# A change to a kernel

A Trainium2 kernel in raw Bass. Each change is traced through the code before it is run; then its result is given, and at the end why.

## The inputs

From the reference program:

~~~python
kernel_name = 'mk_macaron_d1_jaxref_r2_87d737'
~~~

The reference program's inputs, by name, type and shape:

~~~text
L0_attn_x: float32 [2, 4096, 512]
L0_attn_Wq: float32 [512, 512]
L0_attn_Wk: float32 [512, 512]
L0_attn_Wv: float32 [512, 512]
L0_attn_Wo: float32 [512, 512]
L0_attn_bo: float32 [512]
L0_ffn_attn_mask: bool [2048, 2048]
L0_ffn_Wg: float32 [512, 16]
L0_ffn_Wq: float32 [16, 512, 64]
L0_ffn_bq: float32 [16, 64]
L0_ffn_Wkv: float32 [16, 512, 128]
L0_ffn_bkv: float32 [16, 128]
L0_ffn_Wo: float32 [16, 64, 512]
L0_ffn_bo: float32 [512]
L0_ffn_ln_g: float32 [512]
L0_ffn_ln_b: float32 [512]
~~~

## The kernel

This version passes the check below. Parts that the changes do not touch are left out, as marked.

~~~python
from contextlib import ExitStack
import concourse.bass as bass
from concourse import mybir
P = 128
BATCH, LEN, E = 2, 4096, 512
H, D = 16, 32
QUADS = P // D
GROUPS = E // P
C = 128
CHUNKS = LEN // C
DA = D + 1
TOK = BATCH * C
# ... lines 13 to 33 left out
class Signal:
    def __init__(self, sem, per, by=1, base=0):
        self.sem, self.per, self.by, self.base = sem, per, by, base
    def upto(self, i, k=0):
        return self.sem, self.at(i, k)
    def at(self, i, k=0):
        return i * (self.per * self.by) + (self.base + self.by * (k + 1))
def build(nc, x, Wq, Wk, Wv, Wo, attn_bo, ln_g, ln_b, out):
    with ExitStack() as ctx:
        def sb(name, shape, dt=F32):
            return ctx.enter_context(nc.sbuf_tensor(name, shape, dt))
        def ps(name, shape=(P, E), dt=F32):
            return ctx.enter_context(nc.psum_tensor(name, list(shape), dt))
        def sem(name):
            return ctx.enter_context(nc.semaphore(name))
        def sig(name, per, by=1, base=0):
            return Signal(sem(name), per, by, base)
# ... lines 51 to 53 left out
        gain = sb("gain", [P, E])
        shift = sb("shift", [P, E])
        obias = sb("obias", [P, E])
# ... lines 57 to 59 left out
        wT = [sb(f"wT{m}", [P, 2, GROUPS, E], F16) for m in range(4)]
# ... lines 61 to 70 left out
        out_scale = sb("out_scale", [P, 1])
        X = sb("X", [P, 2, BATCH, E])
        X1 = sb("X1", [P, BATCH, E])
        X1BO = sb("X1BO", [P, 2, BATCH, E])
        XH = sb("XH", [P, BATCH, 2, E], F16)
# ... lines 76 to 85 left out
        rstd2 = sb("rstd2", [P, BATCH])
# ... lines 87 to 90 left out
        PHI = sb("PHI", [P, 4, E])
# ... lines 92 to 96 left out
        AM = sb("AM", [P, 4, E])
        A = sb("A", [P, BATCH, 2, GROUPS, E], F16)
# ... lines 99 to 107 left out
        ATTN = sb("ATTN", [P, BATCH, 2, E], F16)
        AT = sb("AT", [P, BATCH, 2, E], F16)
        X2 = sb("X2", [P, BATCH, E])
        Y = sb("Y", [P, BATCH, E])
# ... lines 112 to 114 left out
        TP = [ps(f"TP{i}") for i in range(2)]
        PJ2 = ps("PJ", (P, 2, E))
        PJ = [PJ2[:, i] for i in range(2)]
        SC = [ps(f"SC{i}") for i in range(2)]
        AV2 = ps("AV", (P, 2, E))
# ... lines 120 to 140 left out
        stat0_raw, stat0_done = sig("stat0_raw", 2), sig("stat0_done", 2)
        stat1_raw, stat1_done = sig("stat1_raw", 2), sig("stat1_done", 2)
        stat2_raw, stat2_done = sig("stat2_raw", 2), sig("stat2_done", 2)
        var0_done, var1_done, var2_done = sig("var0_done", 1), sig("var1_done", 1), sig("var2_done", 1)
        neg_mean_done, offset1_done = sig("neg_mean_done", 1), sig("offset1_done", 1)
        rstd0_done, rstd1_done, rstd2_done = sig("rstd0_done", 1), sig("rstd1_done", 1), sig("rstd2_done", 1)
        x1bo_done = sig("x1bo_done", 1)
        g0_done, g2_done = sig("g0_done", 2), sig("g2_done", 2)
        x_gained, x1_done, xn_done = sig("x_gained", 2), sig("x1_done", 2), sig("xn_done", 2)
        x_hi, x_lo = sig("x_hi", 2), sig("x_lo", 2)
        q_filled, q_exp, q_relu = sig("q_filled", 2), sig("q_exp", 2), sig("q_relu", 2)
        q_phi, q_hi, q_lo, q_spread = sig("q_phi", 2), sig("q_hi", 2), sig("q_lo", 2), sig("q_spread", 2)
        k_filled, k_exp, k_relu = sig("k_filled", 2), sig("k_exp", 2), sig("k_relu", 2)
        k_phi, k_hi, k_lo, k_spread = sig("k_phi", 2), sig("k_hi", 2), sig("k_lo", 2), sig("k_spread", 2)
        v_filled, v_hi, v_lo = sig("v_filled", 2), sig("v_hi", 2), sig("v_lo", 2)
        x_turned = [sig(f"x_turned{b}", 1, 16) for b in range(BATCH)]
        q_turned = [sig(f"q_turned{b}", 1, 16) for b in range(BATCH)]
        k_turned = [sig(f"k_turned{b}", 1, 16) for b in range(BATCH)]
        attn_turned = [sig(f"attn_turned{b}", 1, 16) for b in range(BATCH)]
        sc_filled, sc_masked = sig("sc_filled", 8), sig("sc_masked", 4)
        sc_copied, sc_cut = sig("sc_copied", 4), sig("sc_cut", 4)
        a_hi, a_lo = sig("a_hi", 8), sig("a_lo", 8)
        a_lo_last = sig("a_lo_last", 4)
        av_filled, den_done, rden_done, attn_done = (sig("av_filled", 4), sig("den_done", 2),
                                                     sig("rden_done", 2), sig("attn_done", 2))
        st_filled = sig("st_filled", 4)
        s_added, s_hi, s_lo = sig("s_added", 2), sig("s_hi", 2), sig("s_lo", 2)
        attn_hi, attn_lo = sig("attn_hi", 2), sig("attn_lo", 2)
        out_filled, x2_done = sig("out_filled", 2), sig("x2_done", 2)
# ... lines 170 to 176 stand in the diff
        NORMS = AV2[:, 0]
        spare = [SC[0], SC[1], AV2[:, 1]]
        W_BANKS = PJ + [spare[k % 3] for k in range(4 * GROUPS - 2)]
        W_REUSE = len(PJ + spare)
        class Step:
            def __init__(self, t, r):
                self.t, self.r = t, r
                self.number = isinstance(t, int)
            def chunk(self, ahead):
                return self.t * 2 + (self.r + ahead)
            def parity(self, ahead):
                return (self.r + ahead) % 2
            def pair(self, ahead, by):
                return self.t * by + ((self.r + ahead) // 2 + 1) * by
            def has(self, ahead):
                return not self.number or 0 <= self.chunk(ahead) < steps
            def before(self):
                if self.number and self.chunk(0) == -1:
                    return Step(0, steps + 2)
                return Step(self.t, self.r - 1)
        def run(eng, body):
            for s in range(1, 4):
                body(Step(0, s))
            with eng.Fori(2, steps // 2 - 2) as t:
                body(Step(t, 0))
                body(Step(t, 1))
            for s in range(steps - 4, steps - 2):
                body(Step(0, s))
        def pair_wait(eng, sems, st, ahead, by):
            eng.wait_ge(sems[st.parity(ahead)], st.pair(ahead, by))
        passed = {e: sem(f"passed_{e}") for e in ("sp", "pool", "dve", "act")}
# ... lines 208 to 211 left out
        def _(sp):
            def load_x(i):
                sp.dma_start(X[:, i], x[:, i * C:(i + 1) * C, :].rearrange("b p e -> p b e")).then_inc(x_loaded[i], 16)
            load_x(0)
            sp.dma_start(gain[:], ln_g.rearrange("(a n) -> a n", a=1).to_broadcast([P, E])).then_inc(gain_loaded, 16)
            sp.dma_start(shift[:], ln_b.rearrange("(a n) -> a n", a=1).to_broadcast([P, E])).then_inc(shift_loaded, 16)
            def load_w(j):
                m = W_ORDER[j]
                sp.dma_start(wnat[m], weights[m].rearrange("(c p) e -> p c e", p=P)).then_inc(w_loaded[m], 16)
            def load_bias():
                sp.dma_start(obias[:], attn_bo.rearrange("(a n) -> a n", a=1).to_broadcast([P, E])).then_inc(obias_loaded, 16)
# ... lines 223 to 226 left out
            def ops(st):
                s, n, f, back = st.chunk(0), st.chunk(1), st.chunk(2), st.chunk(-1)
                PROJECT, ATTEND, FRONT, FINISH = st.has(1), st.has(0), st.has(2), st.has(-1)
                class Ops:
                    def turn_x(b):
                        if not FRONT:
                            return
                        if PROJECT:
                            sp.wait_ge(*v_filled.upto(n, b))
                            stand(sp, "sp")
                        sp.wait_ge(*x_lo.upto(f, b))
                        stand(sp, "sp")
                        sp.dma_start_transpose(XT[:, :, :, b * C:(b + 1) * C].rearrange("p f c t -> p (f c) t"),
                                               XH[:, b].rearrange("p f e -> p (f e)")).then_inc(x_turned[b].sem, 16)
                    def turn_k(b):
                        if not PROJECT:
                            return
                        if FINISH:
                            sp.wait_ge(*sc_filled.upto(back, 4 * b + 3))
                            stand(sp, "sp")
                        sp.wait_ge(*k_lo.upto(n, b))
                        stand(sp, "sp")
                        sp.wait_ge(*k_spread.upto(n, b))
                        stand(sp, "sp")
                        sp.dma_start_transpose(KS[st.parity(1)][:, :, b * C:(b + 1) * C],
                                               KN[st.parity(1)][:, b].rearrange("p h s d -> p (h s d)")).then_inc(k_turned[b].sem, 16)
                    def turn_q(b):
                        if not PROJECT:
                            return
                        if FINISH:
                            sp.wait_ge(*av_filled.upto(back, 2 * b + 1))
                            stand(sp, "sp")
                        else:
                            sp.wait_ge(wT_hi, (4 if ATTEND else 3) * GROUPS)
                        sp.wait_ge(*q_lo.upto(n, b))
                        stand(sp, "sp")
                        sp.wait_ge(*q_spread.upto(n, b))
                        stand(sp, "sp")
                        sp.dma_start_transpose(QS[st.parity(1)][:, :, b * C:(b + 1) * C],
                                               QN[:, b].rearrange("p h s d -> p (h s d)")).then_inc(q_turned[b].sem, 16)
                    def turn_attn(b):
                        if not ATTEND:
                            return
                        if FINISH:
                            sp.wait_ge(*out_filled.upto(back, b))
                            stand(sp, "sp")
                        sp.wait_ge(*attn_lo.upto(s, b))
                        stand(sp, "sp")
# ... lines 275 to 282 stand in the diff
                prev.turn_q(0)
                prev.turn_attn(0)
                prev.turn_q(1)
                prev.turn_attn(1)
                prev.turn_x(0)
                prev.turn_x(1)
                prev.turn_k(1)
                now.turn_k(0)
            def opening():
                early, first, second = ops(Step(0, -2)), ops(Step(0, -1)), ops(Step(0, 0))
# ... lines 293 to 296 left out
                first.turn_k(0)
                first.turn_q(0)
                first.turn_x(0)
                first.turn_x(1)
                first.turn_q(1)
                first.turn_k(1)
                second.turn_k(0)
# ... lines 304 to 310 stand in the diff
                fourth.turn_x(0)
                fourth.turn_x(1)
                fourth.turn_q(1)
                fourth.turn_k(1)
                third.turn_k(0)
                third.turn_q(0)
                third.turn_k(1)
                third.turn_q(1)
                third.turn_attn(0)
                third.turn_attn(1)
                second.turn_attn(0)
# ... lines 322 to 327 stand in the diff
        def _(pool):
            g = nc.gpsimd
            count = [0]
            def link(ins):
                count[0] += 1
                ins.then_inc(pool_step, 1)
                pool.wait_ge(pool_step, count[0])
# ... lines 335 to 346 left out
            def ops(st):
                s, n, f, back = st.chunk(0), st.chunk(1), st.chunk(2), st.chunk(-1)
                PROJECT, ATTEND, FRONT, FINISH = st.has(1), st.has(0), st.has(2), st.has(-1)
                class Ops:
                    def x1_bias():
                        if not PROJECT:
                            return
                        if not ATTEND:
                            pool.wait_ge(obias_loaded, 16)
                        pool.wait_ge(*x1_done.upto(n, 1))
                        if FINISH:
                            pool.wait_ge(*x2_done.upto(back, 1))
                        g.tensor_tensor(X1BO[:, st.parity(1)], X1[:],
                                        obias[:].unsqueeze(1).to_broadcast([P, BATCH, E]), ALU.add).then_inc(x1bo_done.sem, 1)
                    def rstd0_of_x():
# ... lines 362 to 367 left out
                        g.tensor_scalar(var0[:], stat0[:, :, 1], 1.0 + EPS, EPS * EPS, ALU.mult, ALU.add).then_inc(var0_done.sem, 1)
                        pool.wait_ge(*var0_done.upto(f))
                        g.tensor_tensor(rstd0[:], var0[:], neg_half[:], ALU.pow).then_inc(rstd0_done.sem, 1)
                    def rstd1_of_x1():
# ... lines 372 to 378 left out
                        g.tensor_scalar(var1[:], stat1[:, :, 1], 1.0, EPS, ALU.mult, ALU.add).then_inc(var1_done.sem, 1)
                        g.tensor_tensor(neg_mean[:], stat1[:, :, 0], minus_one[:], ALU.mult).then_inc(neg_mean_done.sem, 1)
# ... lines 381 to 384 left out
                        g.tensor_tensor(offset1[:], neg_mean[:], rstd1[:], ALU.mult).then_inc(offset1_done.sem, 1)
                    def rstd2_of_x2():
                        if not FINISH:
                            return
                        if st.has(-2):
                            pool.wait_ge(*g2_done.upto(st.chunk(-2), 1))
                        pool.wait_ge(*stat2_done.upto(back, 1))
                        stand(pool, "pool")
                        g.tensor_scalar(var2[:], stat2[:, :, 1], 1.0 + EPS, EPS * EPS, ALU.mult, ALU.add).then_inc(var2_done.sem, 1)
                        pool.wait_ge(*var2_done.upto(back))
# ... lines 395 to 402 stand in the diff
                            pool.wait_ge(*g2_done.upto(st.chunk(-2), 1))
                        else:
                            pool.wait_ge(*u_scaled.upto(0, b))
                        pool.wait_ge(*stat2_done.upto(back, b))
                        g.tensor_scalar(var2[:, b:b + 1], stat2[:, b, 1:2], 1.0 + EPS, EPS * EPS, ALU.mult, ALU.add).then_inc(var2_tile.sem, 1)
# ... lines 408 to 416 stand in the diff
                        k = b * GROUPS + hg
                        pool.wait_ge(*sc_copied.upto(s, k // 2))
                        stand(pool, "pool")
                        am = AM[:, k % 4].rearrange("p (h q) -> p h q", h=QUADS)
                        g.affine_select(out=am, in_=am, compare_op=ALU.is_ge, fill=0.0, base=0,
                                        pattern=[[0, QUADS], [1, C]], channel_multiplier=-1).then_inc(sc_cut.sem, 1)
                    def split_a(b, hg):
                        if not ATTEND:
# ... lines 425 to 430 left out
                    def spread_k(b):
# ... lines 432 to 435 left out
                        hi = KN[st.parity(1)][:, b]
# ... lines 437 to 443 left out
                    def split_s(b):
                        if not (ATTEND and PROJECT):
# ... lines 446 to 451 left out
            def body(st):
                now, prev = ops(st), ops(st.before())
# ... lines 454 to 475 left out
            def opening():
                early, first, second = ops(Step(0, -2)), ops(Step(0, -1)), ops(Step(0, 0))
# ... lines 478 to 499 left out
            def closing():
                fourth, third, second, last = ops(Step(0, steps - 3)), ops(Step(0, steps - 2)), ops(Step(0, steps - 1)), ops(Step(0, steps))
# ... lines 502 to 526 left out
                third.split_a(1, 3)
                third.spread_q(1)
                second.split_a(0, 0)
                third.split_s(0)
                second.split_a(0, 2)
                third.split_s(1)
# ... lines 533 to 538 stand in the diff
                second.rstd2_of_tile(1)
                second.sum_y(0)
# ... lines 541 to 547 stand in the diff
        def _(act):
            a = nc.scalar
            act.wait_ge(consts_done, 1)
            a.activation(spark[:], low_rows[:], ACT.Exp)
            def square(j):
                m = W_ORDER[j]
                act.wait_ge(w_loaded[m], 16)
# ... lines 555 to 557 left out
            def w_half(j, c):
# ... lines 559 to 561 left out
                a.activation(wT[m][:, HI, c], W_BANKS[k][:], ACT.Copy, scale=w_scale[:, m:m + 1]).then_inc(wT_hi, 1)
            def ops(st):
                s, n, f, back = st.chunk(0), st.chunk(1), st.chunk(2), st.chunk(-1)
                PROJECT, ATTEND, FRONT, FINISH = st.has(1), st.has(0), st.has(2), st.has(-1)
                class Ops:
                    def next_x():
                        if not st.has(4) or (st.number and st.chunk(4) < 2):
                            return
                        act.wait_ge(*x_gained.upto(f, 1))
                        stand(act, "act")
                        start = st.chunk(4) * C
                        a.dma_start(X[:, st.parity(4)], x[:, bass.ds(start, C), :].rearrange("b p e -> p b e")).then_inc(x_loaded[st.parity(4)], 16)
                    def store_y():
                        if not FINISH:
                            return
                        act.wait_ge(*y_done.upto(back, 1))
                        stand(act, "act")
# ... lines 579 to 590 stand in the diff
                        act.wait_ge(*rstd0_done.upto(f))
                        if not PROJECT:
                            act.wait_ge(gain_scaled, 1)
                        else:
                            act.wait_ge(*x_lo.upto(n, b))
                        a.activation(TP[b][:], gain[:], ACT.Identity, bias=1.0, scale=rstd0[:, b:b + 1]).then_inc(g0_done.sem, 1)
                    def back_scale(b):
# ... lines 598 to 604 left out
                        a.activation(TP[b][:], gain[:], ACT.Identity, bias=1.0, scale=rstd2[:, b:b + 1]).then_inc(g2_done.sem, 1)
                    def normalise(b):
# ... lines 607 to 609 left out
                        if ATTEND:
                            act.wait_ge(*attn_lo.upto(s, b))
                        a.activation(TP[b][:], X1[:, b], ACT.Identity, bias=offset1[:, b:b + 1],
                                     scale=rstd1[:, b:b + 1]).then_inc(xn_done.sem, 1)
                    def x_half(b):
# ... lines 615 to 619 left out
                        a.activation(XH[:, b, HI], TP[b][:], ACT.Copy, scale=X_UP).then_inc(x_hi.sem, 1)
                    def exp_relu_k(b):
# ... lines 622 to 624 left out
                        if not ATTEND:
# ... lines 626 to 628 left out
                        a.activation(PHI[:, b], PJ[b], ACT.Exp, scale=inv_scale[:, 1:2]).then_inc(k_exp.sem, 1)
                        a.activation(PJ[b], PJ[b], ACT.Relu, scale=inv_scale[:, 1:2]).then_inc(k_relu.sem, 1)
                    def exp_relu_q(b):
# ... lines 632 to 634 left out
                        if not ATTEND:
# ... lines 636 to 638 left out
                        a.activation(PHI[:, 2 + b], PJ[b], ACT.Exp, scale=inv_scale[:, 0:1]).then_inc(q_exp.sem, 1)
                        a.activation(PJ[b], PJ[b], ACT.Relu, scale=inv_scale[:, 0:1]).then_inc(q_relu.sem, 1)
                    def q_half(b):
# ... lines 642 to 644 left out
                        if ATTEND:
                            act.wait_ge(*q_turned[b].upto(s))
                        a.activation(QN[:, b, :, Q_HI:Q_LO], PJ[b].rearrange("p (h d) -> p h d", d=D).unsqueeze(2).to_broadcast([P, H, Q_LO - Q_HI, D]),
                                     ACT.Copy, scale=f_scale[:, 0:1]).then_inc(q_hi.sem, 1)
                    def k_half(b):
# ... lines 650 to 654 left out
                        a.activation(KN[st.parity(1)][:, b, :, K_HI], PHI[:, b].rearrange("p (h d) -> p h d", d=D),
                                     ACT.Copy, scale=f_scale[:, 1:2]).then_inc(k_hi.sem, 1)
                    def copy_scores(b, hg):
                        if not (ATTEND and PROJECT):
# ... lines 659 to 665 left out
                        a.activation(AM[:, k % 4], SC[hg % 2][:], ACT.Copy, scale=SUM_DOWN).then_inc(sc_copied.sem, 1)
                    def split_a(b, hg):
                        if not ATTEND:
# ... lines 669 to 676 left out
                        a.activation(A[:, b, HI, hg], AM[:, k % 4], ACT.Copy).then_inc(a_hi.sem, 1)
                    def v_half(b):
# ... lines 679 to 684 left out
                        a.activation(VN[st.parity(1)][:, b, HI, :, 0:D], PJ[b].rearrange("p (h d) -> p h d", h=H),
                                     ACT.Copy, scale=V_SCALE).then_inc(v_hi.sem, 1)
                    def sums(b):
                        if not ATTEND:
# ... lines 689 to 694 left out
                    def attn_half(b):
                        if not ATTEND:
# ... lines 697 to 700 left out
                        a.activation(ATTN[:, b, HI], (TP if PROJECT else SC)[b][:], ACT.Copy, scale=ATTN_UP).then_inc(attn_hi.sem, 1)
                    def s_half(b):
                        if not (ATTEND and PROJECT):
# ... lines 704 to 707 left out
                        a.activation(SC_HI[:, b], S[:, b], ACT.Copy, scale=low_rows[:, 0:1]).then_inc(s_hi.sem, 1)
                return Ops
            def body(st):
                now, prev = ops(st), ops(st.before())
# ... lines 712 to 733 left out
                prev.store_y()
# ... lines 735 to 749 left out
            def opening():
                early, first, second = ops(Step(0, -2)), ops(Step(0, -1)), ops(Step(0, 0))
# ... lines 752 to 812 left out
            def closing():
                fourth, third, second, last = ops(Step(0, steps - 3)), ops(Step(0, steps - 2)), ops(Step(0, steps - 1)), ops(Step(0, steps))
                fourth.back_scale(1)
                fourth.copy_scores(1, 3)
                fourth.sums(0)
                fourth.q_half(0)
                fourth.split_a(1, 1)
                fourth.split_a(1, 2)
                fourth.split_a(1, 3)
                fourth.exp_relu_q(1)
# ... lines 823 to 829 stand in the diff
                fourth.normalise(0)
                fourth.normalise(1)
                fourth.x_half(0)
                third.copy_scores(0, 1)
                fourth.x_half(1)
                fourth.s_half(0)
                fourth.v_half(1)
                third.copy_scores(0, 3)
                third.split_a(0, 0)
                third.split_a(0, 1)
# ... lines 840 to 845 stand in the diff
                third.exp_relu_k(1)
                third.k_half(0)
                third.k_half(1)
                third.exp_relu_q(0)
                third.copy_scores(1, 1)
                third.sums(0)
# ... lines 852 to 854 left out
                third.copy_scores(1, 3)
                third.attn_half(0)
                third.exp_relu_q(1)
                third.split_a(1, 2)
                third.split_a(1, 3)
                third.q_half(1)
# ... lines 861 to 867 stand in the diff
                third.s_half(0)
                third.attn_half(1)
                third.v_half(1)
                third.s_half(1)
                second.split_a(1, 0)
                second.sums(0)
# ... lines 874 to 886 stand in the diff
            v = nc.vector
            count = [0]
            def link(ins):
                count[0] += 1
                ins.then_inc(dve_setup, 1)
                dve.wait_ge(dve_setup, count[0])
# ... lines 893 to 899 left out
            def half_gain():
                dve.wait_ge(gain_loaded, 16)
                v.tensor_scalar(gain[:], gain[:], 0.5, None, ALU.mult).then_inc(gain_scaled, 1)
            def half_shift():
                dve.wait_ge(shift_loaded, 16)
                v.tensor_scalar(shift[:], shift[:], 0.5, None, ALU.mult).then_inc(shift_scaled, 1)
# ... lines 906 to 909 left out
            def top_norm(j):
                dve.wait_ge(norm_turned, j + 1)
                v.tensor_reduce(norm_max[:, j:j + 1], NORMS[0:1, j * P:(j + 1) * P], mybir.AxisListType.X, ALU.max).then_inc(norm_max_done, 1)
            def scale_w(j):
                m = W_ORDER[j]
                at = slice(m, m + 1)
                dve.wait_ge(norm_spread, j + 1)
                link(v.tensor_scalar(pow2[:, at].bitcast(U32), NORMS[:, j * P:j * P + 1].bitcast(U32), 1, EXP_BITS,
                                     ALU.logical_shift_right, ALU.bitwise_and))
                link(v.reciprocal(rpow2[:, at], pow2[:, at]))
                v.tensor_scalar(w_scale[:, at], rpow2[:, at], TOP / HALF_EXP, None, ALU.mult).then_inc(w_scaled, 1)
                dve.wait_ge(w_scaled, j + 1)
            def scale_rest(j):
                m = W_ORDER[j]
                at = slice(m, m + 1)
                if m < 2:
                    v.tensor_scalar(inv_scale[:, at], pow2[:, at], HALF_EXP / (TOP * X_UP), None, ALU.mult)
                    link(v.tensor_scalar(f_bound[:, at], pow2[:, at], 32.0 * HALF_EXP, 1.0, ALU.mult, ALU.max))
                    link(v.reciprocal(f_scale[:, at], f_bound[:, at]))
                    ins = v.tensor_scalar(f_scale[:, at], f_scale[:, at], TOP, None, ALU.mult)
                    if j == 1:
                        link(ins)
                        link(v.tensor_tensor(den_eps[:], f_scale[:, 0:1], f_scale[:, 1:2], ALU.mult))
                        ins = v.tensor_scalar(den_eps[:], den_eps[:], SUM_DOWN * ATTN_UP, EPS, ALU.mult, ALU.mult)
                    ins.then_inc(scales_done, 1)
                    dve.wait_ge(scales_done, j + 1)
                if j == 3:
                    link(v.tensor_tensor(out_scale[:], pow2[:, 2:3], pow2[:, 3:4], ALU.mult))
                    link(v.tensor_scalar(out_scale[:], out_scale[:], HALF_EXP / (X_UP * V_SCALE * TOP), HALF_EXP / TOP,
                                         ALU.mult, ALU.mult))
            def w_low(j, c):
                m, k = W_ORDER[j], j * GROUPS + c
                dve.wait_ge(wT_hi, k + 1)
                v.scalar_tensor_tensor(wT[m][:, LO, c], W_BANKS[k][:], w_scale[:, m:m + 1], wT[m][:, HI, c],
                                       ALU.mult, ALU.subtract).then_inc(wT_lo, 1)
            def ops(st):
                s, n, f, back = st.chunk(0), st.chunk(1), st.chunk(2), st.chunk(-1)
                PROJECT, ATTEND, FRONT, FINISH = st.has(1), st.has(0), st.has(2), st.has(-1)
                class Ops:
                    def front_stats(b):
# ... lines 950 to 955 left out
                        v.bn_stats(raw[:, b], X[:, st.parity(2), b]).then_inc(stat0_raw.sem, 1)
# ... lines 957 to 965 left out
                    def front_gain(b):
# ... lines 967 to 970 left out
                        v.scalar_tensor_tensor(TP[b][:], X[:, st.parity(2), b], stat0[:, b, 0:1], TP[b][:],
                                               ALU.subtract, ALU.mult).then_inc(x_gained.sem, 1)
                    def front_x1(b):
                        if not FRONT:
                            return
                        dve.wait_ge(*x_gained.upto(f, b))
                        if b == 0 and PROJECT:
                            dve.wait_ge(*x1bo_done.upto(n))
# ... lines 979 to 981 left out
                        v.scalar_tensor_tensor(X1[:, b], TP[b][:], stat0[:, b, 0:1], shift[:],
                                               ALU.add, ALU.add).then_inc(x1_done.sem, 1)
                    def front_stats1(b):
# ... lines 985 to 989 left out
                        v.bn_stats(raw1[:, b], X1[:, b]).then_inc(stat1_raw.sem, 1)
# ... lines 991 to 999 left out
                    def x_low(b):
# ... lines 1001 to 1003 left out
                        v.scalar_tensor_tensor(XH[:, b, LO], TP[b][:], X_UP, XH[:, b, HI],
                                               ALU.mult, ALU.subtract).then_inc(x_lo.sem, 1)
                    def mask(b, hg):
                        if not ATTEND:
# ... lines 1008 to 1016 left out
                        v.tensor_tensor(AM[:, k % 4].rearrange("p (h q) -> p h q", h=QUADS),
                                        SC[hg % 2][:].rearrange("p (h q) -> p h q", h=QUADS),
                                        causal[:].unsqueeze(1).to_broadcast([P, QUADS, C]),
                                        ALU.mult).then_inc(sc_masked.sem, 1)
                    def split_a(b, hg):
                        if not ATTEND or PROJECT or hg % 2 == 0:
# ... lines 1023 to 1026 left out
                    def phi_q(b):
# ... lines 1028 to 1030 left out
                        v.scalar_tensor_tensor(PJ[b], PHI[:, 2 + b], 1.0, PJ[b],
                                               ALU.min, ALU.add).then_inc(q_phi.sem, 1)
                    def low_q(b):
# ... lines 1034 to 1036 left out
                        v.scalar_tensor_tensor(QN[:, b, :, Q_LO], PJ[b].rearrange("p (h d) -> p h d", d=D), f_scale[:, 0:1],
                                               QN[:, b, :, Q_HI], ALU.mult, ALU.subtract).then_inc(q_lo.sem, 1)
                    def phi_k(b):
# ... lines 1040 to 1042 left out
                        v.scalar_tensor_tensor(PHI[:, b], PHI[:, b], 1.0, PJ[b],
                                               ALU.min, ALU.add).then_inc(k_phi.sem, 1)
                    def low_k(b):
# ... lines 1046 to 1048 left out
                        v.scalar_tensor_tensor(KN[st.parity(1)][:, b, :, K_LO], PHI[:, b].rearrange("p (h d) -> p h d", d=D), f_scale[:, 1:2],
                                               KN[st.parity(1)][:, b, :, K_HI], ALU.mult, ALU.subtract).then_inc(k_lo.sem, 1)
                    def low_v(b):
# ... lines 1052 to 1054 left out
                        v.scalar_tensor_tensor(VN[st.parity(1)][:, b, LO, :, 0:D], PJ[b].rearrange("p (h d) -> p h d", h=H),
                                               V_SCALE, VN[st.parity(1)][:, b, HI, :, 0:D],
                                               ALU.mult, ALU.subtract).then_inc(v_lo.sem, 1)
                    def reciprocals(b):
                        if not ATTEND:
# ... lines 1060 to 1064 left out
                    def quotient(b):
                        if not ATTEND:
# ... lines 1067 to 1075 left out
                        v.tensor_tensor((TP if PROJECT else SC)[b][:].rearrange("p (f h d) -> p f h d", f=2, d=D), av[:, :, :, 0:D],
                                        RDEN[:, b].unsqueeze(3).to_broadcast([P, 2, H // 2, D]),
                                        ALU.mult).then_inc(attn_done.sem, 1)
                    def add_s(b):
                        if not (ATTEND and PROJECT):
# ... lines 1081 to 1085 left out
                        v.scalar_tensor_tensor(S[:, b], AV2[:, :, 0:WIDTH], SUM_DOWN, S[:, b],
                                               ALU.mult, ALU.add).then_inc(s_added.sem, 1)
                    def attn_low(b):
                        if not ATTEND:
                            return
                        dve.wait_ge(*attn_hi.upto(s, b))
                        v.scalar_tensor_tensor(ATTN[:, b, LO], (TP if PROJECT else SC)[b][:], ATTN_UP, ATTN[:, b, HI],
                                               ALU.mult, ALU.subtract).then_inc(attn_lo.sem, 1)
                    def add_out(b):
                        if not ATTEND:
                            return
                        dve.wait_ge(*out_filled.upto(s, b))
                        if b == 0:
                            dve.wait_ge(*x1bo_done.upto(s))
                        if FINISH:
                            dve.wait_ge(*x2_gained.upto(back, b))
                            if not PROJECT:
                                dve.wait_ge(*x2_shifted.upto(0, b))
                        v.scalar_tensor_tensor(X2[:, b], PJ[b], out_scale[:], X1BO[:, st.parity(0), b],
                                               ALU.mult, ALU.add).then_inc(x2_done.sem, 1)
                    def out_stats(b):
                        if not ATTEND:
                            return
                        dve.wait_ge(*x2_done.upto(s, b))
# ... lines 1110 to 1112 left out
                    def out_mean(b):
                        if not ATTEND:
# ... lines 1115 to 1121 left out
                    def back_gain(b):
# ... lines 1123 to 1126 left out
                        v.scalar_tensor_tensor(TP[b][:], X2[:, b], stat2[:, b, 0:1], TP[b][:],
                                               ALU.subtract, ALU.mult).then_inc(x2_gained.sem, 1)
                    def add_out_part(h):
                        half = slice(h * E // 2, (h + 1) * E // 2)
                        dve.wait_ge(*out_filled.upto(s, 1 + h))
                        dve.wait_ge(*x1bo_done.upto(s))
                        dve.wait_ge(*x2_gained.upto(back, 1))
                        dve.wait_ge(*x2_shifted.upto(0, 1))
                        v.scalar_tensor_tensor(X2[:, 1, half], (PJ[1], SC[0])[h][:, half], out_scale[:], X1BO[:, st.parity(0), 1, half],
                                               ALU.mult, ALU.add).then_inc(x2_done.sem, 1)
                    def out_stats_part(h):
                        half = slice(h * E // 2, (h + 1) * E // 2)
                        dve.wait_ge(*x2_done.upto(s, 1 + h))
                        v.bn_stats(raw2_part[:, h], X2[:, 1, half]).then_inc(stat2_raw.sem, 1)
                    def out_mean_tile(b):
                        dve.wait_ge(*stat2_raw.upto(s, 2 * b))
                        dve.wait_ge(*x2_gained.upto(back, b))
                        dve.wait_ge(*var2_tile.upto(0, b))
                        v.bn_aggr(stat2[:, b], raw2_part[:] if b else raw2[:, 0]).then_inc(stat2_done.sem, 1)
                    def gain_u(b):
                        dve.wait_ge(*stat2_done.upto(back, b))
                        if not ATTEND:
# ... lines 1149 to 1160 stand in the diff
                        dve.wait_ge(*x2_gained.upto(back, b))
                        if b == 0 and st.has(-2):
                            dve.wait_ge(*y_stored.upto(st.chunk(-2)))
                        v.scalar_tensor_tensor(Y[:, b], TP[b][:], stat2[:, b, 0:1], shift[:],
                                               ALU.add, ALU.add).then_inc(y_done.sem, 1)
                return Ops
            def body(st):
                now, prev = ops(st), ops(st.before())
# ... lines 1169 to 1214 left out
            def opening():
                early, first, second = ops(Step(0, -2)), ops(Step(0, -1)), ops(Step(0, 0))
# ... lines 1217 to 1307 left out
            def closing():
                fourth, third, second, last = ops(Step(0, steps - 3)), ops(Step(0, steps - 2)), ops(Step(0, steps - 1)), ops(Step(0, steps))
# ... lines 1310 to 1389 left out
                second.out_stats(0)
                second.out_mean_tile(0)
                second.add_out_part(0)
                second.out_stats_part(0)
                last.gain_u(0)
                second.add_out_part(1)
# ... lines 1396 to 1403 stand in the diff
            t_ = nc.tensor
            pe.wait_ge(consts_done, 1)
            def w_turn(j, c):
                m, k = W_ORDER[j], j * GROUPS + c
                pe.wait_ge(w_loaded[m], 16)
                if k >= W_REUSE:
# ... lines 1410 to 1421 left out
            def ops(st):
                s, n, f, back = st.chunk(0), st.chunk(1), st.chunk(2), st.chunk(-1)
                PROJECT, ATTEND, FRONT, FINISH = st.has(1), st.has(0), st.has(2), st.has(-1)
                cur = st.parity(0)
                def project(m_, b, filled):
                    todo = [(c, w, m) for c in range(GROUPS) for w, m in PASSES]
                    for c, w, m in todo:
                        ins = t_.matmul(PJ[b], XT[:, w, c, b * C:(b + 1) * C], wT[m_][:, m, c, :],
                                        start=(c, w, m) == todo[0], stop=(c, w, m) == todo[-1])
                    ins.then_inc(filled.sem, 1)
                class Ops:
                    def project_q(b):
                        if not PROJECT:
                            return
                        if not ATTEND:
# ... lines 1437 to 1439 left out
                    def project_k(b):
                        if not PROJECT:
                            return
                        if not ATTEND:
                            pe.wait_ge(wT_lo, GROUPS)
                        pe.wait_ge(*x_turned[b].upto(n))
                        if FINISH:
                            pe.wait_ge(*x2_done.upto(back, b))
                        elif ATTEND:
                            pe.wait_ge(*v_lo.upto(s, b))
                        project(1, b, k_filled)
                    def project_v(b):
                        if not PROJECT:
                            return
                        if not ATTEND:
# ... lines 1455 to 1457 left out
                    def scores(b, hg):
                        if not ATTEND:
# ... lines 1460 to 1473 left out
                        for h in range(QUADS):
                            head = hg * QUADS + h
                            ins = t_.matmul(SC[hg % 2][:, h * C:(h + 1) * C], KS[cur][0:STACK, head, b * C:(b + 1) * C],
                                            QS[cur][0:STACK, head, b * C:(b + 1) * C], start=True, stop=True)
                        ins.then_inc(sc_filled.sem, 1)
                    def attend(b, hf):
                        if not ATTEND:
# ... lines 1481 to 1494 left out
                        for j in range(H // 2):
                            head = hf * (H // 2) + j
                            hg, h = divmod(head, QUADS)
                            to = AV2[:, hf, j * DA:(j + 1) * DA]
                            t_.matmul(to, QS[cur][:, head, b * C:(b + 1) * C], SS[:, b, hf, j * DA:(j + 1) * DA],
                                      start=True, stop=False)
                            for w, m in PASSES:
                                ins = t_.matmul(to, A[:, b, w, hg, h * C:(h + 1) * C], VN[cur][:, b, m, head, :],
                                                start=False, stop=(w, m) == PASSES[-1])
                        ins.then_inc(av_filled.sem, 1)
                    def update(b, hf):
                        if not (ATTEND and PROJECT):
# ... lines 1507 to 1515 left out
                    def project_out(b):
                        if not ATTEND:
# ... lines 1518 to 1521 left out
                        else:
                            pe.wait_ge(*x2_done.upto(back, b))
                        todo = [(c, w, m) for c in range(GROUPS) for w, m in PASSES]
                        for c, w, m in todo:
                            ins = t_.matmul(PJ[b], AT[:, b, w, c * C:(c + 1) * C], wT[3][:, m, c, :],
                                            start=(c, w, m) == todo[0], stop=(c, w, m) == todo[-1])
                        ins.then_inc(out_filled.sem, 1)
                    def project_out_part(b, h):
                        half = slice(h * E // 2, (h + 1) * E // 2)
                        pe.wait_ge(*attn_turned[b].upto(s))
                        pe.wait_ge(*x2_done.upto(back, b))
                        todo = [(c, w, m) for c in range(GROUPS) for w, m in PASSES]
                        for c, w, m in todo:
                            ins = t_.matmul((PJ[1], SC[0])[h][:, half], AT[:, b, w, c * C:(c + 1) * C], wT[3][:, m, c, half],
                                            start=(c, w, m) == todo[0], stop=(c, w, m) == todo[-1])
                        ins.then_inc(out_filled.sem, 1)
                return Ops
            def body(st):
                now, prev = ops(st), ops(st.before())
# ... lines 1541 to 1564 left out
            def opening():
                first, second = ops(Step(0, -1)), ops(Step(0, 0))
# ... lines 1567 to 1609 left out
            def closing():
                fourth, third, second = ops(Step(0, steps - 3)), ops(Step(0, steps - 2)), ops(Step(0, steps - 1))
# ... lines 1612 to 1665 left out
_OUTS = [((BATCH, LEN, E), 'float32')]
# ... lines 1667 to 1684 left out
~~~

## The check

Each version is built for the chip and then run in the instruction-level simulator with its race detector on. The run must end, and the outputs must be finite and agree with the reference within bounds. A version can fail by a data race, a semaphore race, a deadlock, NaN or inf, wrong values, a read of memory that it has not written, or a refusal by the build. The simulator fills memory that was never written with NaN and refuses most reads of bytes that still belong to an earlier tile.

## Change 1, to the kernel above

~~~diff
--- before.py
+++ after.py
@@ -170,7 +170,8 @@
         x2_gained, y_done = sig("x2_gained", 2), sig("y_done", 2)
         y_stored = sig("y_stored", 1, 16)
         x2_shifted, u_scaled, y_summed = sig("x2_shifted", 2), sig("u_scaled", 2), sig("y_summed", 2)
-        var2_tile, rstd2_tile, y_last = sig("var2_tile", 2), sig("rstd2_tile", 2), sig("y_last", 2)
+        x1bo_shifted, w_made = sem("x1bo_shifted"), sem("w_made")
+        var2_tile, rstd2_tile, y_last = sig("var2_tile", 2), sig("rstd2_tile", 2), sem("y_last")
         steps = CHUNKS
         weights = (Wq, Wk, Wv, Wo)
         W_ORDER = (1, 0, 2, 3)
@@ -275,8 +276,8 @@
                         sp.dma_start_transpose(AT[:, b].rearrange("p f (c t) -> p (f c) t", t=C),
                                                ATTN[:, b].rearrange("p f e -> p (f e)")).then_inc(attn_turned[b].sem, 16)
                     def store_tile(b):
-                        sp.wait_ge(*y_summed.upto(0, b))
-                        sp.dma_start(out[b, bass.ds(back * C, C), :], Y[:, b]).then_inc(y_stored.sem, 16)
+                        sp.wait_ge(*y_summed.upto(back - (steps - 2), b))
+                        sp.dma_start(out[b, bass.ds(back * C, C), :], (Y if ATTEND else X1)[:, b]).then_inc(y_stored.sem, 16)
                 return Ops
             def body(st):
                 now, prev = ops(st), ops(st.before())
@@ -304,7 +305,7 @@
             opening()
             run(sp, body)
             def closing():
-                fourth, third, second = ops(Step(0, steps - 3)), ops(Step(0, steps - 2)), ops(Step(0, steps - 1))
+                fourth, third, second, last = ops(Step(0, steps - 3)), ops(Step(0, steps - 2)), ops(Step(0, steps - 1)), ops(Step(0, steps))
                 fourth.turn_q(0)
                 fourth.turn_attn(0)
                 fourth.turn_attn(1)
@@ -322,6 +323,7 @@
                 second.turn_attn(1)
                 second.store_tile(0)
                 second.store_tile(1)
+                last.store_tile(0)
             closing()
             sp.wait_ge(y_stored.sem, y_stored.at(steps - 1, 2))
         @block.gpsimd
@@ -395,8 +397,12 @@
                         g.tensor_tensor(rstd2[:], var2[:], neg_half[:], ALU.pow).then_inc(rstd2_done.sem, 1)
                     def x2_shift(b):
                         pool.wait_ge(*x_gained.upto(back, b))
-                        pool.wait_ge(*x2_done.upto(back, b if ATTEND else 2 * b))
+                        pool.wait_ge(*x2_done.upto(back, b))
                         g.tensor_tensor(X[:, st.parity(-1), b], X2[:, b], shift[:], ALU.add).then_inc(x2_shifted.sem, 1)
+                    def x1bo_shift():
+                        pool.wait_ge(*x_gained.upto(s, 1))
+                        pool.wait_ge(*x1bo_done.upto(s))
+                        g.tensor_tensor(X[:, st.parity(0), 1], X1BO[:, st.parity(0), 1], shift[:], ALU.add).then_inc(x1bo_shifted, 1)
                     def rstd2_of_tile(b):
                         end = back - (steps - 2)
                         if ATTEND:
@@ -408,9 +414,11 @@
                         pool.wait_ge(*var2_tile.upto(end, b))
                         g.tensor_tensor(rstd2[:, b:b + 1], var2[:, b:b + 1], neg_half[:, b:b + 1], ALU.pow).then_inc(rstd2_tile.sem, 1)
                     def sum_y(b):
-                        pool.wait_ge(*u_scaled.upto(0, b))
-                        pool.wait_ge(*x2_shifted.upto(0, b))
-                        g.tensor_tensor(Y[:, b], Y[:, b], X[:, st.parity(-1), b], ALU.add).then_inc(y_summed.sem, 1)
+                        end = back - (steps - 2)
+                        pool.wait_ge(*u_scaled.upto(end, b))
+                        pool.wait_ge(*x2_shifted.upto(end, b))
+                        to = (Y if ATTEND else X1)[:, b]
+                        g.tensor_tensor(to, to, X[:, st.parity(-1), b], ALU.add).then_inc(y_summed.sem, 1)
                     def cut(b, hg):
                         if not (ATTEND and PROJECT):
                             return
@@ -533,6 +541,7 @@
                 second.split_a(1, 0)
                 second.split_a(1, 2)
                 third.x1_bias()
+                second.x1bo_shift()
                 second.x2_shift(0)
                 second.rstd2_of_tile(0)
                 second.x2_shift(1)
@@ -541,7 +550,7 @@
                 second.sum_y(1)
                 last.x2_shift(0)
                 last.rstd2_of_tile(0)
-                last.x2_shift(1)
+                last.sum_y(0)
                 last.rstd2_of_tile(1)
             closing()
         @block.scalar
@@ -579,12 +588,13 @@
                         a.dma_start(out[:, bass.ds(back * C, C), :].rearrange("b p e -> p b e"), Y[:]).then_inc(y_stored.sem, 16)
                     def scale_u(b):
                         act.wait_ge(*x2_gained.upto(back, b))
-                        act.wait_ge(*rstd2_tile.upto(0, b))
-                        act.wait_ge(*y_stored.upto(st.chunk(-2)))
-                        a.activation(Y[:, b], TP[b][:], ACT.Copy, scale=rstd2[:, b:b + 1]).then_inc(u_scaled.sem, 1)
-                    def store_last(b):
-                        act.wait_ge(*y_last.upto(0, b))
-                        a.dma_start(out[b, bass.ds(back * C, C), :], X[:, st.parity(-1), b]).then_inc(y_stored.sem, 16)
+                        act.wait_ge(*rstd2_tile.upto(back - (steps - 2), b))
+                        if ATTEND:
+                            act.wait_ge(*y_stored.upto(st.chunk(-2)))
+                        a.activation((Y if ATTEND else X1)[:, b], TP[b][:], ACT.Copy, scale=rstd2[:, b:b + 1]).then_inc(u_scaled.sem, 1)
+                    def store_last():
+                        act.wait_ge(y_last, 1)
+                        a.dma_start(out[1, bass.ds(back * C, C), :], X[:, st.parity(-1), 1]).then_inc(y_stored.sem, 16)
                     def front_scale(b):
                         if not FRONT:
                             return
@@ -823,7 +833,6 @@
                 fourth.attn_half(0)
                 fourth.q_half(1)
                 fourth.v_half(0)
-                fourth.store_y()
                 fourth.sums(1)
                 fourth.k_half(1)
                 fourth.attn_half(1)
@@ -840,6 +849,7 @@
                 third.split_a(0, 2)
                 fourth.s_half(1)
                 third.split_a(0, 3)
+                fourth.store_y()
                 third.exp_relu_k(0)
                 third.back_scale(0)
                 third.back_scale(1)
@@ -861,7 +871,6 @@
                 second.split_a(0, 0)
                 second.split_a(0, 1)
                 third.sums(1)
-                third.store_y()
                 third.v_half(0)
                 second.split_a(0, 2)
                 second.split_a(0, 3)
@@ -874,13 +883,14 @@
                 second.split_a(1, 1)
                 second.split_a(1, 2)
                 second.split_a(1, 3)
+                third.store_y()
                 second.attn_half(0)
                 second.sums(1)
                 second.attn_half(1)
                 second.scale_u(0)
                 second.scale_u(1)
-                last.store_last(0)
-                last.store_last(1)
+                last.scale_u(0)
+                last.store_last()
             closing()
         @block.vector
         def _(dve):
@@ -1149,12 +1159,18 @@
                             dve.wait_ge(*u_scaled.upto(0, b))
                         v.scalar_tensor_tensor(TP[b][:], X2[:, b], stat2[:, b, 0:1], gain[:],
                                                ALU.subtract, ALU.mult).then_inc(x2_gained.sem, 1)
-                    def last_y(b):
-                        dve.wait_ge(*x2_gained.upto(back, b))
-                        dve.wait_ge(*x2_shifted.upto(1, b))
-                        dve.wait_ge(*rstd2_tile.upto(1, b))
-                        at = X[:, st.parity(-1), b]
-                        v.scalar_tensor_tensor(at, TP[b][:], rstd2[:, b:b + 1], at, ALU.mult, ALU.add).then_inc(y_last.sem, 1)
+                    def make_w(h):
+                        half = slice(h * E // 2, (h + 1) * E // 2)
+                        dve.wait_ge(*out_filled.upto(s, 1 + h))
+                        dve.wait_ge(x1bo_shifted, 1)
+                        at = X[:, st.parity(0), 1, half]
+                        v.scalar_tensor_tensor(at, (PJ[1], SC[0])[h][:, half], out_scale[:], at, ALU.mult, ALU.add).then_inc(w_made, 1)
+                    def last_y():
+                        dve.wait_ge(*x2_gained.upto(back, 1))
+                        dve.wait_ge(w_made, 2)
+                        dve.wait_ge(*rstd2_tile.upto(1, 1))
+                        at = X[:, st.parity(-1), 1]
+                        v.scalar_tensor_tensor(at, TP[1][:], rstd2[:, 1:2], at, ALU.mult, ALU.add).then_inc(y_last, 1)
                     def back_y(b):
                         if not FINISH:
                             return
@@ -1396,8 +1412,9 @@
                 second.out_stats_part(1)
                 second.out_mean_tile(1)
                 last.gain_u(1)
-                last.last_y(0)
-                last.last_y(1)
+                second.make_w(0)
+                second.make_w(1)
+                last.last_y()
             closing()
         @block.tensor
         def _(pe):
~~~

### Trace

1. The hunks in order.
 - Semaphores: adds raw `x1bo_shifted` and `w_made`; `y_last` becomes a raw semaphore.
 - SP: `store_tile` gets the index `back - (steps - 2)` and reads Y or X1; `closing` adds `last.store_tile(0)`.
 - Pool: the `x2_shift` wait is simplified; `x1bo_shift` writes X[:, 1, 1]; `sum_y` is generalised; `last.sum_y(0)` replaces `last.x2_shift(1)`.
 - ACT: `scale_u` can write X1; `store_last` covers batch 1 only; two `store_y` calls move later.
 - DVE: `make_w` reads PJ[1] and SC[0] and updates X; `last_y` covers batch 1 only.

2. Indices. `steps` is 4096/128 = 32. `second` is chunk 31, with `back` = 30, parity(0) = 1, parity(-1) = 0 and ATTEND true. `last` is chunk 32, with `back` = 31, parity(-1) = 1 and ATTEND false. So `second` keeps Y and `last` takes X1. `end` is 0 for `second` and 1 for `last`.

3. Do the counts of `u_scaled`, `x2_shifted` and `y_summed` meet their waits? Each has `per` 2, so `upto(1, 0)` = 3. `u_scaled`: second 0, second 1, last 0 give 1, 2, 3. `x2_shifted`: the same three calls give 3. `y_summed`: the same three give 3. `last.sum_y(0)` and `last.store_tile(0)` each wait for 3, which is reached. Nothing printed waits for 4 on any of these; the old `x2_shifted.upto(1, 1)` went with the old `last_y`.

4. `x2_shift` now waits `x2_done.upto(back, b)`. For second these are 61 and 62; for last, b = 0, the value is 63, the increment of `second.add_out(0)`. The old expression `2 * b` also gave 0 there. The part adds supply 64 and 65 and are not needed for tile 0. The counts agree.

5. `y_stored` has `per` 1 and `by` 16. Stores of chunks 0 to 29 give 480. Two tiles of chunk 30 and two of chunk 31 give 64 more, 544. The final wait is `at(31, 2)` = 496 + 48 = 544. Can a partial count fool `second.scale_u`, which waits `upto(29)` = 480? The Trainium skill warns that two DMAs in flight on one semaphore can fill each other's count. `third.store_y` waits for `y_done` of chunk 29, whose `back_y(0)` waited for `upto(28)` = 464, so the earlier store had landed. The tile stores come only after `y_summed`, hence after `scale_u(0)` had seen 480. The last two stores share only the final total, where every increment is needed.

6. Do the later `store_y` calls close a cycle? `fourth.store_y` needs `y_done` of chunk 28 and releases `third.back_y` through 464. `third.back_y` also needs `x2_gained` of chunk 29, which comes through `third.back_scale`, placed after `fourth.store_y` on ACT. So the new place delays no DVE instruction that ACT work before the store could need. `third.store_y` releases only `second.scale_u`, which follows it on ACT. Its own producer `third.back_y` has its store wait met by then. The DVE order in lines 1310 to 1389 is left out, but moving a store later on ACT adds no wait ahead of what it passes.

7. `x1bo_shift` writes X[:, 1, 1], the chunk 31 input. Are its readers finished? It waits `x_gained.upto(31, 1)` = 64, the last DVE read of that slice; the statistic used by that gain came earlier. No load follows chunk 31. Its input X1BO[:, 1] is written by `third.x1_bias`, whose parity(1) is 31 % 2 = 1, and `x1bo_done.upto(31)` = 32 orders the two Pool instructions. All operands are SBUF, which suits Pool. `second.x2_shift` writes slot 0 and `last.x2_shift(0)` writes X[:, 1, 0], both disjoint.

8. Is X1[:, 0] free when `last.scale_u(0)` overwrites it? The late readers are `fourth.normalise` on ACT, the DVE statistics and `third.x1_bias` on Pool. The write waits `x2_gained.upto(31, 0)` = 63, from `last.gain_u(0)`. That waits `stat2_done`, which follows `second.add_out(0)`, and `add_out` has for b = 0 `dve.wait_ge(*x1bo_done.upto(s))`. So the Pool read is ordered before. The normalise result fed the projections and attention behind that same `x2_done`, and the statistics fed normalise. No front remains to write X1 again.

9. Can TP[0] or rstd2 be stale? `last.scale_u(0)` waits `rstd2_tile.upto(1, 0)` = 3, counted second 0, second 1, last 0. `last.rstd2_of_tile(0)` waits `u_scaled.upto(0, 0)` before rewriting the column. `last.rstd2_of_tile(1)` writes column 1 only, while ACT reads column 0. TP[0] holds the chunk 31 gain after 63.

10. `last.sum_y(0)` now sits before `last.rstd2_of_tile(1)` on Pool. Does it deadlock? It needs u_scaled 3, from ACT, which needs rstd2_tile 3 (earlier on Pool) and `gain_u(0)`. On DVE `last.gain_u(0)` stands before `add_out_part(1)` and `out_mean_tile(1)`; its wait is `stat2_done` of tile 0. Nothing there needs the rstd of tile 1. ACT issues `last.scale_u(0)` before `store_last`, so `y_last` does not block it. The chain runs forward.

11. `make_w` waits `out_filled.upto(31, 1 + h)` = 64 and 65, the two part projections, and `x1bo_shifted` at 1. PJ[1] and SC[0] halves were read by `add_out_part`; no printed later operation writes them, as `project_out_part` ends the work on these banks and gain_u writes TP. ACT at that time reads TP[0], another bank, so the bank rule of the Trainium skill is not met. One PSUM tensor and two SBUF operands with equal starts suit VectorE.

12. Value of tile 1: X becomes X1BO + shift, then plus PJ × out_scale, which is X2 + shift. `last_y` adds TP[1] × rstd2, where TP[1] is (X2 − mean) × gain, as before. It waits `w_made` 2, `x2_gained` 64 and `rstd2_tile.upto(1, 1)` = 4. The w_made wait matters, since the Trainium skill says a same-engine read after write on VectorE is not safe by order alone. `store_last` waits for the single `y_last` increment and stores `out[1]`; SP stores `out[0]`.

13. The riskiest new access is the ACT write into X1[:, 0] against Pool's `x1_bias` read; `dve.wait_ge(*x1bo_done.upto(s))` in `add_out` closes it, carried by x2_gained. No fault remains from the printed lines, so the forecast is a pass; the residual doubt lies in the left-out closing order on DVE.

Verdict before the run: it passes the check (chance of passing: 88 in 100).

### Result

The version passed the check.

## Why change 1 passed

A near version failed with a semaphore race:

~~~text
SemaphoreRace: Activation (I-2767) waits for semaphore $193 y_stored >= 496, which can be met by SP (I-595) (incremented it to 496) and also by SP (I-597) (incremented it to 512): on hardware the wait may pass after either.
~~~

From that version to this one:

~~~diff
--- before.py
+++ after.py
@@ -278,5 +278,5 @@
                     def store_tile(b):
                         sp.wait_ge(*y_summed.upto(back - (steps - 2), b))
-                        sp.dma_start(out[b, bass.ds(back * C, C), :], Y[:, b]).then_inc(y_stored.sem, 16)
+                        sp.dma_start(out[b, bass.ds(back * C, C), :], (Y if ATTEND else X1)[:, b]).then_inc(y_stored.sem, 16)
                 return Ops
             def body(st):
@@ -418,5 +418,6 @@
                         pool.wait_ge(*u_scaled.upto(end, b))
                         pool.wait_ge(*x2_shifted.upto(end, b))
-                        g.tensor_tensor(Y[:, b], Y[:, b], X[:, st.parity(-1), b], ALU.add).then_inc(y_summed.sem, 1)
+                        to = (Y if ATTEND else X1)[:, b]
+                        g.tensor_tensor(to, to, X[:, st.parity(-1), b], ALU.add).then_inc(y_summed.sem, 1)
                     def cut(b, hg):
                         if not (ATTEND and PROJECT):
@@ -591,7 +592,5 @@
                         if ATTEND:
                             act.wait_ge(*y_stored.upto(st.chunk(-2)))
-                        else:
-                            act.wait_ge(*y_stored.upto(st.chunk(-2), b))
-                        a.activation(Y[:, b], TP[b][:], ACT.Copy, scale=rstd2[:, b:b + 1]).then_inc(u_scaled.sem, 1)
+                        a.activation((Y if ATTEND else X1)[:, b], TP[b][:], ACT.Copy, scale=rstd2[:, b:b + 1]).then_inc(u_scaled.sem, 1)
                     def store_last():
                         act.wait_ge(y_last, 1)
~~~

The easiest place to break was the buffer for tile 0 of `last`. Y[:, 0] may still be being read by the store that `second.store_tile(0)` issued, so reusing it needs proof that this one store has landed.

The near version took that proof from `act.wait_ge(*y_stored.upto(st.chunk(-2), b))`. With chunk 30 and b = 0 that is 30·16 + 16 = 496. The message says I-595 raises `y_stored` to 496 and I-597 raises it to 512. These are likely the stores of tiles 0 and 1 by `second`. Both add to one semaphore, and only a `y_summed` wait stands between them, not a wait for the first store to land, so 496 does not say which landed. The DMA page gives the rule: two DMAs in flight sharing a semaphore can fill each other's count.

This version has no such wait. `(Y if ATTEND else X1)[:, b]` in `scale_u`, `sum_y` and `store_tile` moves tile 0 of `last` into X1. X1[:, 0] is free by then: `x2_gained.upto(31, 0)` = 63 comes after `second.add_out(0)`, whose `dve.wait_ge(*x1bo_done.upto(s))` follows Pool's read of X1.

Two kinds of `y_stored` wait are printed around these stores. The 480 in `second.scale_u` is met before the first tile store can issue. The final one is 544 = 480 + 4·16, which needs every store.

The trace in hindsight. Steps 5 and 8 decided it: step 5 shows that 480 and 544 cannot be met ambiguously, and step 8 that X1[:, 0] is free. Step 10 is false in saying of `last.gain_u(0)` "its wait is `stat2_done` of tile 0": with ATTEND false it also has `dve.wait_ge(*u_scaled.upto(0, b))`, which is 1 for b = 0. `second.scale_u(0)` supplies it, so no cycle follows. Step 6 says "releases only `second.scale_u`", but the final wait of 544 also needs that store's 16.

Step 8 rested on the call of `second.add_out(0)`, in left-out lines. The pass settles the doubt about the left-out DVE closing order for the simulator; no chip run is shown.

To carry over. When a change splits one store into several DMAs on one semaphore, check each wait on it: a threshold that can be reached without every increment of the stores in flight does not prove that a given one landed. A buffer with other, finished readers can remove the need for that wait.
